# A change to a kernel

A Trainium2 kernel in raw Bass. Each change is traced through the code before it is run; then its result is given, and at the end why.

## The inputs

The reference program's inputs, by name, type and shape:

~~~text
x: float32 [16, 100, 256]
ctx_768: float32 [16, 361, 192]
L0_attn_w_qkvff: float32 [1280, 256]
L0_attn_w_gated: float32 [256, 256]
L0_attn_b_gated: float32 [256]
L0_attn_w_proj: float32 [256, 256]
L0_attn_b_proj: float32 [256]
L0_attn_gn_w: float32 [256]
L0_attn_gn_b: float32 [256]
L0_attn_w_ff: float32 [256, 512]
L0_attn_rms_w: float32 [256]
L0_xattn_Wq: float32 [256, 256]
L0_xattn_bq: float32 [256]
L0_xattn_Wk: float32 [192, 256]
L0_xattn_bk: float32 [256]
L0_xattn_Wv: float32 [192, 256]
L0_xattn_bv: float32 [256]
L0_xattn_Wo: float32 [256, 256]
L0_xattn_bo: float32 [256]
L0_ffn_Wg: float32 [8, 256]
L0_ffn_W1: float32 [8, 512, 256]
L0_ffn_W2: float32 [8, 512, 256]
L0_ffn_W3: float32 [8, 256, 512]
L1_attn_W_in: float32 [256, 4256]
L1_attn_conv_w: float32 [2176, 1, 4]
L1_attn_conv_b: float32 [2176]
L1_attn_A_log: float32 [32]
L1_attn_D_param: float32 [32]
L1_attn_dt_bias: float32 [32]
L1_attn_norm_w: float32 [2048]
L1_attn_W_out: float32 [2048, 256]
L1_xattn_Wq: float32 [256, 1024]
L1_xattn_Wk: float32 [192, 1024]
L1_xattn_Wv: float32 [192, 1024]
L1_xattn_Wo: float32 [1024, 256]
L1_xattn_bo: float32 [256]
L1_ffn_rhs: float32 [256, 256]
~~~

## The kernel

This version passes the check below. Parts that the changes do not touch are left out, as marked.

~~~python
import numpy as np
import concourse.bass as bass
from concourse import mybir
from contextlib import ExitStack
NB, T, C = 16, 100, 256
NT = NB * T
KV, CK = 361, 192
KO = (0, 120, 240)
KC = 121
EPS = 1e-5
def constants():
    f = np.float32
# ... lines 13 to 24 left out
    scale = (sv[None, :].astype(np.float64) ** power[:, None].astype(np.float64)).astype(f)
# ... lines 26 to 30 left out
    for sc in (scale, (f(1) / scale).astype(f)):
# ... lines 32 to 40 left out
class Lane:
# ... lines 42 to 52 left out
    def do(self, fn, *tokens):
        self.wait(*tokens)
        self.n += 1
        if self.eng is not None:
            fn(self.eng).then_inc(self.sem, 1)
        return (self.sem, self.n)
    def load(self, dst, src, sem, *tokens):
        self.wait(*tokens)
        sem[1] += 16
        if self.eng is not None:
            self.eng.dma_start(dst, src).then_inc(sem[0], 16)
# ... lines 64 to 71 left out
class Ring:
    def __init__(self, bufs):
        self.bufs = bufs
        self.free = [[] for _ in bufs]
        self.i = -1
    def take(self):
        self.i = (self.i + 1) % len(self.bufs)
        return self.i, self.bufs[self.i], self.free[self.i]
def build(nc, A, out):
    f32, bf16, f16, i32 = mybir.dt.float32, mybir.dt.bfloat16, mybir.dt.float16, mybir.dt.int32
    ACT, ALU, AX = mybir.ActivationFunctionType, mybir.AluOpType, mybir.AxisListType
    with ExitStack() as ctx:
# ... lines 84 to 94 left out
        def at(region, name, shape, dt=f32):
            size = int(np.prod(shape[1:])) * (2 if dt in (bf16, f16) else 4)
            o = pos[region]
            pos[region] = o + (size + 31) // 32 * 32
            assert pos[region] <= limit[region], (region, name, pos[region])
            if name not in placed:
                placed[name] = nc.alloc_sbuf_tensor_at(name, list(shape), dt, offset=base + o)
            return placed[name]
        def schedule(active, eng):
# ... lines 104 to 106 left out
            PE, V, S, G, D = lanes = [Lane(sem(f"lane{i}")[0]) for i in range(5)]
# ... lines 108 to 118 left out
            RA, RB, RC = Ring(banks[0:4]), Ring(banks[4:6]), Ring(banks[6:8])
# ... lines 120 to 130 left out
            def mm(ps, pairs, **kw):
                def fn(e):
                    for n, (l, r) in enumerate(pairs):
                        last = e.matmul(ps, l, r, start=(n == 0), stop=(n == len(pairs) - 1), **kw)
                    return last
                return fn
            def warm(n, *tokens):
                idw = ident[:, :].bitcast(bf16)
                _, pa, fa = RA.take()
                def fn(e):
                    for _ in range(n):
                        last = e.matmul(pa[:, 0:256], idw[:, 0:128], idw[:, :], start=True, stop=True)
                    return last
                fa[:] = [PE.do(fn, t_id, *fa, *tokens)]
# ... lines 145 to 192 left out
            def three(lh, ll, rh, rl):
                return [(lh, rh), (lh, rl), (ll, rh)]
# ... lines 195 to 200 left out
            def layernorm(b, r, t_r, fr_r, transposed=True, dst=None, done=None, d1=1, d2=2):
# ... lines 202 to 205 left out
                t_p = G.do(lambda e: e.tensor_tensor(st[:, 9:10], st[:, 8:9], half[0:T, 16:17], ALU.pow), t, t_half)
# ... lines 207 to 214 left out
                def turned():
# ... lines 216 to 221 left out
                    src = ps[:, 0:2 * T].rearrange("p (c t) -> p c t", c=2)
# ... lines 223 to 258 left out
            def front(g):
                bs = slice(4 * g, 4 * g + 4)
# ... lines 261 to 264 left out
                for c in range(2):
# ... lines 266 to 271 left out
                    t_xhT = S.do(lambda e, c=c, ps=ps: e.activation(xt_[:, c, :], ps[:, 0:400], ACT.Copy, scale=cols[:, c:c + 1]), t2, *fxt)
# ... lines 273 to 276 left out
                Gr.update(xt=xt_, fxt=fxt, q=q_, fq=fq)
                for w in range(2):
                    for c in range(2):
                        _, pa, fa = RA.take()
                        col = w * 256 + c * 128
                        ta = PE.do(mm(pa[:, 0:400], [(wq1[:, k, col:col + 128], xt_[:, k, :]) for k in range(2)]), t_xhT, *fa)
                        _, pb, fb = RA.take()
                        tb = PE.do(mm(pb[:, 0:400], [(wsw[:, k, col:col + 128], xt_[:, k, :]) for k in range(2)]), t_xhT, *fb)
# ... lines 285 to 288 left out
                        t1 = V.do(lambda e: e.tensor_tensor(v4(m1[:, :]), v4(pa[:, 0:400]), bc(2 * w), ALU.mult), ta, t_w1, *f1)
# ... lines 290 to 295 left out
                        yield
                Gr["t_qk"] = t3
                _, ff_, ff_free = ffT.take()
                for c in range(4):
                    _, pa, fa = RA.take()
                    col = 768 + c * 128
                    ta = PE.do(mm(pa[:, 0:400], [(wq1[:, k, col:col + 128], xt_[:, k, :]) for k in range(2)]), *fa)
                    t_ff = S.do(lambda e, pa=pa, c=c: e.activation(ff_[:, c, :], pa[:, 0:400], ACT.Gelu), ta, *ff_free)
                    fa[:] = [t_ff]
                    yield
                Gr.update(ff=ff_, ff_free=ff_free, t_ff=t_ff)
            def expand(b):
                Gr, Bt = GR[b // 4], BT[b]
                ts = slice((b % 4) * T, (b % 4) * T + T)
                _, qb_, fqb = qbd.take()
                Bt.update(qb=qb_, fqb=fqb, t_qb=G.do(lambda e: e.tensor_tensor(
                    qb_[:, :, :, :], Gr["q"][:, 0, :, ts].unsqueeze(2).to_broadcast([128, 2, 8, T]),
                    hmask[:, :].unsqueeze(1).unsqueeze(3).to_broadcast([128, 2, 8, T]), ALU.mult), Gr["t_qk"], t_id, *fqb))
            def scores(b):
                Gr, Bt = GR[b // 4], BT[b]
                xt_, q_, qb_ = Gr["xt"], Gr["q"], Bt["qb"]
                ts = slice((b % 4) * T, (b % 4) * T + T)
                _, pv, fv = RC.take()
                t = PE.do(mm(pv[0:T, 0:256], [(xt_[:, k, ts], wq1[:, k, 512:768]) for k in range(2)]), *fv)
                _, v_, fvb = vb.take()
                t_v = S.do(lambda e: e.activation(v_[:, :], pv[0:T, 0:256], ACT.Copy), t, *fvb)
                fv[:] = [t_v]
                _, pg, fg = RC.take()
                t = PE.do(mm(pg[0:T, 0:256], [(xT[:, k, b * T:b * T + T], wg1[:, k, :]) for k in range(2)]), t_xt, t_w1b, *fg)
# ... lines 325 to 328 left out
                for c in range(2):
                    for hh in range(2):
                        _, pa, fa = RA.take()
                        tp = PE.do(mm(pa[0:T, 0:400], [(q_[:, 1, c, ts], qb_[:, c, 4 * hh:4 * hh + 4, :])]), Bt["t_qb"], *fa)
                        h0 = 8 * c + 4 * hh
                        t_st = V.do(lambda e: e.tensor_tensor(
                            st_[:, h0:h0 + 4, :], pa[0:T, 0:400].rearrange("p (h t) -> p h t", h=4), decay[:, h0:h0 + 4, :], ALU.mult), tp, t_w1b, *fst)
                        fa[:] = [t_st]
                t_g = S.do(lambda e: e.activation(g_[:, :], g_[:, :], ACT.Silu), t)
# ... lines 338 to 341 left out
                Bt.update(v=v_, fvb=fvb, t_v=t_v, g=g_, fgb=fgb, t_g=t_g, st=st_, fst=fst, t_st=t_st)
            hd1 = lambda a: a.rearrange("p (h d) -> p h d", h=16)
            bch = lambda a: a.unsqueeze(2).to_broadcast([T, 16, 16])
            def values(b):
                Bt = BT[b]
                st_, v_ = Bt["st"], Bt["v"]
                _, py, fy = RB.take()
                def av(e):
                    for h in range(16):
                        last = e.matmul(py[0:T, 16 * h:16 * h + 16], st_[:, h, :], v_[:, 16 * h:16 * h + 16], start=True, stop=True)
                    return last
                t = PE.do(av, Bt["t_st"], Bt["t_v"], *fy)
# ... lines 354 to 359 left out
                t1 = V.do(lambda e: e.tensor_tensor(hd1(y_[:, 0, :]), hd1(py[0:T, 0:256]), bch(m_[:, 1, :]), ALU.subtract), t1, *fyw)
# ... lines 361 to 364 left out
                t2 = G.do(lambda e: e.tensor_tensor(m_[:, 4, :], m_[:, 3, :], half[0:T, 16:32], ALU.pow), t2)
                t3 = G.do(lambda e: e.tensor_tensor(y_[:, 2, :], Bt["g"][:, :], rows1[:, 2, :], ALU.mult), Bt["t_g"], *fyw)
                Bt.update(y=y_, fyw=fyw, m=m_, fm=fm, t2=t2, t3=t3)
            def gated(b):
# ... lines 369 to 378 left out
                t = G.do(lambda e: e.tensor_tensor(xx[:, 0, :], x[:, b, :], x[:, b, :], ALU.add), t_x, *fxx)
                Bt["xx"] = (xx, fxx, G.do(lambda e: e.tensor_tensor(xx[:, 1, :], xx[:, 0, :], rows1[:, 3, :], ALU.add), t))
            def turn1(b):
                Bt = BT[b]
                y_ = Bt["y"]
                _, pt, fpt = RB.take()
                def tr(e):
                    for c in range(2):
                        last = e.transpose(pt[:, c * T:c * T + T], y_[:, 1, c * 128:c * 128 + 128], ident[0:T, 0:T])
                    return last
                t = PE.do(tr, Bt["t_yg"], *fpt)
                Bt["fyw"][:] = [t]
                _, yt_, fyt = yTb.take()
                t_y = S.do(lambda e: e.activation(yt_[:, :, :], pt[:, 0:2 * T].rearrange("p (c t) -> p c t", c=2), ACT.Copy), t, *fyt)
                fpt[:] = [t_y]
                Bt.update(yt=yt_, fyt=fyt, t_y=t_y)
            def project(b):
                Gr, Bt = GR[b // 4], BT[b]
                ts = slice((b % 4) * T, (b % 4) * T + T)
                ff_, yt_ = Gr["ff"], Bt["yt"]
                xx, fxx, t_xx = Bt["xx"]
                _, po, fo = RC.take()
                pairs = [(ff_[:, k, ts], wf1[:, k, :]) for k in range(4)] + [(yt_[:, k, :], wp1[:, k, :]) for k in range(2)]
                t = PE.do(mm(po[0:T, 0:256], pairs), Bt["t_y"], Gr["t_ff"], *fo)
# ... lines 403 to 406 left out
                t = V.do(lambda e: e.tensor_tensor(r_[:, :], po[0:T, 0:256], xx[:, 1, :], ALU.add), t, t_xx, *fr)
# ... lines 408 to 410 left out
            warm(48)
            for _ in front(0):
                pass
            warm(48)
            expand(0)
            fr_ = iter(())
            for i in range(NB + 5):
                if i < NB:
                    if i + 1 < NB and (i + 1) % 4:
                        expand(i + 1)
                    scores(i)
                if 0 <= i - 1 < NB:
                    values(i - 1)
                if i < NB and i % 4 == 0 and i // 4 < 3:
                    fr_ = front(i // 4 + 1)
                if 0 <= i - 3 < NB:
                    turn1(i - 3)
                next(fr_, None)
                if 0 <= i - 4 < NB:
                    project(i - 4)
                if 0 <= i - 2 < NB:
                    gated(i - 2)
                next(fr_, None)
                if i < NB and i % 4 == 3 and i + 1 < NB:
                    for _ in fr_:
                        pass
                    expand(i + 1)
                tick()
            settle()
            def over():
                settle()
                toks = [q.last() for q in (PE, V, S, G)]
                for q in (V, S, G):
                    q.wait(*toks)
                return toks
            s_ctx = [sem("s_ctx0"), sem("s_ctx1")]
            def xattn(n, toks, Wq, t_wq, Wk, Wv, Wo, t_w, H, hd, scq, extra=None):
                MC = H * hd // 128
                reg = f"x{n}"
                region(reg, R0 if hd == 16 else pos["p5"], whole)
                if hd == 16:
                    ctxb = Ring([at(reg, f"ctx{n}_{i}", [96, 2, KV]) for i in range(2)])
                    QT = Ring([at(reg, f"QT{n}_{i}", [128, MC, 200]) for i in range(2)])
                    KT = Ring([at(reg, f"KT{n}_{i}", [128, MC, KV]) for i in range(2)])
                    VV = Ring([at(reg, f"VV{n}_{i}", [KC, 3, H * hd]) for i in range(2)])
                else:
                    ctxb = Ring([at(reg, f"ctx{n}_{i}", [128, 2, KV]) for i in range(2)])
                    cts = Ring([at(reg, f"cts{i}", [128, 2, 2, KV], f16) for i in range(2)])
# ... lines 459 to 467 stand in the diff
                xb = Ring([at(reg, f"xb{n}_{i}", [T, C]) for i in range(2)])
                if hd == 16:
                    Sc = Ring([at(reg, f"Sc{n}_{i}", [T, KV]) for i in range(4)])
                    qb = Ring([at(reg, f"qb{n}_{i}", [128, 2, 8, T]) for i in range(2)])
                    bvr = at(reg, f"bvr{n}", [128, C])
                    t_bv = D.load(bvr[:, :], A["bv"][:, :], sem(f"s_bv{n}"), *toks)
                bor = at(reg, f"bor{n}", [T, C])
                t_bo = D.load(bor[:, :], A["rows"][:, 5 + n, :], sem(f"s_bo{n}"), t_w, *toks)
                B = [dict() for _ in range(NB)]
                LT, LO = 4, 6
                def prep_q(b0):
                    _, q_, fq = QT.take()
                    wh, wl = Wq
                    tok = slice(b0 * T, b0 * T + 200)
                    for c in range(MC):
                        _, pa, fa = RA.take()
                        cs = slice(c * 128, c * 128 + 128)
                        t = PE.do(mm(pa[:, 0:200], [p for k in range(2) for p in xpair(k, tok, wh[:, k, cs], wl[:, k, cs])]),
                                  t_wq, t_xT1[b0], t_xT1[b0 + 1], *fa)
                        if hd == 16:
                            t = V.do(lambda e, pa=pa, c=c: e.tensor_scalar(q_[:, c, :], pa[:, 0:200], scq[:, 0:1], scq[:, 1 + c:2 + c], ALU.mult, ALU.add), t, *fq)
                        else:
                            t = S.do(lambda e: e.activation(q_[:, 0, c, :], pa[:, 0:200], ACT.Copy, scale=0.0625), t, *fq)
                            t = V.do(lambda e: e.scalar_tensor_tensor(q_[:, 1, c, :], pa[:, 0:200], 0.0625, q_[:, 0, c, :], ALU.mult, ALU.subtract), t)
                        fa[:] = [t]
                        yield
                    B[b0]["q"] = B[b0 + 1]["q"] = (q_, fq, t)
                def keys16(b):
                    i, c_, fc = ctxb.take()
                    t_c = D.load(c_[:, :, :], A["ctxT"][b], s_ctx[i], *fc, *(toks if b < 2 else ()))
                    _, k_, fk = KT.take()
                    for c in range(MC):
                        _, pa, fa = RA.take()
                        t = PE.do(mm(pa[:, 0:KV], [(Wk[:, k, c * 128:c * 128 + 128], c_[:, k, :]) for k in range(2)]), t_c, t_w, *fa)
                        t = S.do(lambda e, pa=pa, c=c: e.activation(k_[:, c, :], pa[:, 0:KV], ACT.Identity, bias=cols[:, 4 + c:5 + c]), t, *fk)
                        fa[:] = [t]
                        yield
                    t_k = t
                    _, v_, fv = VV.take()
                    for j in range(3):
                        _, pa, fa = RA.take()
                        tp = PE.do(mm(pa[0:KC, 0:256], [(c_[:, k, KO[j]:KO[j] + KC], Wv[:, k, :]) for k in range(2)]), *fa)
                        t = V.do(lambda e, pa=pa, j=j: e.tensor_tensor(v_[:, j, :], pa[0:KC, 0:256], bvr[0:KC, :], ALU.add), tp, t_bv, *fv)
                        fa[:] = [t]
                        yield
                    fc[:] = [tp]
                    B[b]["kv"] = (k_, fk, t_k, v_, fv, t)
# ... lines 515 to 521 stand in the diff
                    V.do(lambda e: e.tensor_tensor(sc[:, 7, :], sc[:, 3, :], w5c[:, 0:1], ALU.mult), t)
                    t_sg = V.do(lambda e: e.tensor_tensor(sc[:, 8, :], sc[:, 3, :], w5c[:, 1:2], ALU.mult))
                    yield
# ... lines 525 to 534 stand in the diff
                             (wm[:, ws], s_[:, 0, 1, cs]), (wm[0:64, ws], s_[0:64, 1, 1, cs])]
                        return [(r, l) for l, r in p] if w_moves else p
                    _, k_, fk = KT.take()
                    for c in range(MC):
                        _, pa, fa = RA.take()
                        t = PE.do(mm(pa[:, 0:KV], products(Wk, slice(c * 128, c * 128 + 128), slice(0, KV), False)), t, t_w, *fa)
                        t = S.do(lambda e: e.activation(k_[:, 0, c, :], pa[:, 0:KV], ACT.Copy, scale=2.0 ** -15), t, *fk)
                        t = V.do(lambda e: e.scalar_tensor_tensor(k_[:, 1, c, :], pa[:, 0:KV], 2.0 ** -15, k_[:, 0, c, :], ALU.mult, ALU.subtract), t)
                        fa[:] = [t]
                        yield
                    t_k = t
                    _, v_, fv = VV.take()
                    for j in range(3):
# ... lines 548 to 571 stand in the diff
                        _, qb_, fqb = qb.take()
                        t_q = G.do(lambda e: e.tensor_tensor(
                            qb_[:, :, :, :], q_[:, :, o:o + T].unsqueeze(2).to_broadcast([128, 2, 8, T]),
                            hmask[:, :].unsqueeze(1).unsqueeze(3).to_broadcast([128, 2, 8, T]), ALU.mult), t_q, *fqb)
                        if b % 2:
                            fq[:] = [t_q]
                        B[b].update(qb=qb_, fqb=fqb)
                    B[b].update(k=k_, fk=fk, t_k=t_k, v=v_, fv=fv, t_v=t_v, t_q=t_q, o=o)
                    _, xb_, fxb = xb.take()
                    B[b]["xb"] = (xb_, fxb, G.do(lambda e: e.tensor_tensor(xb_[:, :], x[:, b, :], bor[:, :], ALU.add), t_x1[b], t_bo, *fxb))
                    yield
                heads = [dict() for _ in range(NB * H)]
                def score(i):
                    b, h = divmod(i, H)
                    Bb, Hh = B[b], heads[i]
                    if h == 0:
                        _, Bb["st"], Bb["fst"] = st.take()
                    _, pa, fa = RA.take()
                    c = h * hd // 128
                    if hd == 16:
                        t = PE.do(mm(pa[0:T, 0:KV], [(Bb["qb"][:, c, h % 8, :], Bb["k"][:, c, :])]), Bb["t_q"], Bb["t_k"], *fa)
                    else:
                        ps_ = slice(64 * (h % 2), 64 * (h % 2) + 64)
                        qh, ql = (Bb["q"][0][ps_, m, c, Bb["o"]:Bb["o"] + T] for m in range(2))
                        t = PE.do(mm(pa[0:T, 0:KV], three(qh, ql, Bb["k"][ps_, 0, c, :], Bb["k"][ps_, 1, c, :])),
                                  Bb["t_q"], Bb["t_k"], *fa)
                    if h == H - 1:
                        Bb["fk"][:] = [t]
                        if hd == 16:
                            Bb["fqb"][:] = [t]
                        elif b % 2:
                            Bb["q"][1][:] = [t]
                    s_ = Bb["st"]
                    src = pa[0:T, 0:KV]
                    if hd == 16:
                        _, sc, fsc = Sc.take()
                        t = V.do(lambda e: e.tensor_scalar(sc[:, :], src, -1e4, 1e4, ALU.max, ALU.min), t, *fsc)
                        fa[:] = [t]
                        src = sc[:, :]
                    t_m = V.do(lambda e, src=src: e.tensor_reduce(s_[:, 0, h:h + 1], src, AX.X, ALU.max, negate=True), t,
                               *(Bb["fst"] if h == 0 else ()))
                    _, p_, fp = Pb.take()
                    if hd == 16:
                        t = S.do(lambda e, src=src: e.activation(p_[:, :], src, ACT.Exp, bias=s_[:, 0, h:h + 1], accum_out=s_[:, 1, h:h + 1]), t_m, *fp)
                    else:
                        sg = Bb["sc"][0:T, 7, :]
                        t_m = V.do(lambda e: e.tensor_scalar(s_[:, 3, h:h + 1], s_[:, 0, h:h + 1], sg, None, ALU.mult), t_m, Bb["t_sg"])
                        t = S.do(lambda e: e.activation(p_[:, :], src, ACT.Exp, bias=s_[:, 3, h:h + 1], scale=sg, accum_out=s_[:, 1, h:h + 1]), t_m, *fp)
                    if hd == 16:
                        fsc[:] = [t]
                    else:
                        fa[:] = [t]
                    Hh.update(p=p_, fp=fp, t=t)
                    Bb["t_exp"] = t
                def turn(i):
                    Hh = heads[i]
                    _, ps, fps = RB.take()
                    def fn(e):
                        for j in range(3):
                            last = e.transpose(ps[0:KC, j * T:j * T + T], Hh["p"][:, KO[j]:KO[j] + KC], ident[0:T, 0:T])
                        return last
                    t = PE.do(fn, Hh["t"], *fps)
# ... lines 634 to 643 stand in the diff
                    fps[:] = [t]
                    Hh.update(pt=pt, fpt=fpt, t_pt=t)
                def outp(i):
                    b, h = divmod(i, H)
                    Bb, Hh = B[b], heads[i]
                    per = min(H, 512 // hd)
                    if h % per == 0:
# ... lines 651 to 662 stand in the diff
                        Bb["fv"][:] = [t]
                    if h % per == per - 1:
                        h0 = h - per + 1
                        s_ = Bb["st"]
                        if h0 == 0:
                            _, Bb["on"], Bb["fon"] = On.take()
                        tr_ = V.do(lambda e: e.reciprocal(s_[:, 2, h0:h0 + per], s_[:, 1, h0:h0 + per]), heads[i]["t"])
                        on = Bb["on"]
                        t = V.do(lambda e: e.tensor_tensor(
                            on[:, h0 * hd:(h + 1) * hd].rearrange("p (h d) -> p h d", d=hd),
                            po[0:T, 0:per * hd].rearrange("p (h d) -> p h d", d=hd),
                            s_[:, 2, h0:h0 + per].unsqueeze(2).to_broadcast([T, per, hd]), ALU.mult), t, tr_, *Bb["fon"])
                        Bb["fpo"][:] = [t]
                        if h == H - 1:
                            Bb["fst"][:] = [t]
                            Bb["t_on"] = t
                def finish(b):
                    Bb = B[b]
                    on = Bb["on"]
                    _, ot, fot = OT.take()
                    for c0 in range(0, MC, 4):
# ... lines 684 to 689 left out
                        tp = PE.do(fn, Bb["t_on"], *fps)
                        src = ps[:, 0:m * T].rearrange("p (c t) -> p c t", c=m)
                        if hd == 16:
                            t = V.do(lambda e: e.tensor_copy(ot[:, c0:c0 + m, :], src), tp, *fot)
                        else:
                            t = S.do(lambda e: e.activation(ot[:, 0, c0:c0 + m, :], src, ACT.Copy), tp, *fot)
                            t = V.do(lambda e: e.tensor_tensor(ot[:, 1, c0:c0 + m, :], src, ot[:, 0, c0:c0 + m, :], ALU.subtract), t)
                        fps[:] = [t]
                    Bb["fon"][:] = [tp]
                    def close():
                        _, po, fpo = RB.take()
                        if hd == 16:
                            pairs = [(ot[:, k, :], Wo[:, k, :]) for k in range(MC)]
                        else:
                            pairs = [p for k in range(MC) for p in three(ot[:, 0, k, :], ot[:, 1, k, :], Wo[0][:, k, :], Wo[1][:, k, :])]
                        tp = PE.do(mm(po[0:T, 0:256], pairs), t, *fpo)
                        fot[:] = [tp]
                        xb_, fxb, t_xb = Bb["xb"]
                        _, r_, fr = rb.take()
                        if hd == 16:
                            tr_ = V.do(lambda e: e.tensor_tensor(r_[:, :], po[0:T, 0:256], xb_[:, :], ALU.add), tp, t_xb, *fr)
                        else:
                            tr_ = V.do(lambda e: e.scalar_tensor_tensor(r_[:, :], po[0:T, 0:256], Bb["sc"][0:T, 8, :], xb_[:, :], ALU.mult, ALU.add), tp, t_xb, *fr)
                            Bb["fsc"][:] = [tr_, Bb["t_exp"]]
                        fpo[:] = [tr_]
                        fxb[:] = [tr_]
                        layernorm(b, r_[:, :], tr_, fr, transposed=extra is None, done=extra and (lambda t: extra(b, t)), d1=2, d2=4)
                    later.append([2, close])
# ... lines 718 to 735 stand in the diff
                        for _ in range(2 if MC > 2 else 1):
                            next(todo, None)
                    if 0 <= i - LT < total:
                        turn(i - LT)
                    if 0 <= i - LO < total:
                        outp(i - LO)
                    if (i - LO - 2) % H == H - 1 and 0 <= (i - LO - 2) // H < NB:
                        finish((i - LO - 2) // H)
                    tick()
                settle()
            toks = over()
            wq2s = at("wx", "wq2s", [128, 2, 2, C], f16)
            scq = at("wx", "scq", [128, 7, 1])
            scq2 = at("wx", "scq2", [128, 3])
            for _ in (g := wrapped(scales(scq, wq2[:, :, :].rearrange("p k n -> p (k n)").unsqueeze(1), t_w2))):
                pass
            t = cut(wq2s[:, 0, :, :], wq2s[:, 1, :, :], wq2[:, :, :], scq[:, 5, :], g.result)
            t1 = V.do(lambda e: e.tensor_scalar(scq2[:, 0:1], scq[:, 6, :], 0.25, None, ALU.mult), g.result)
            t2 = V.do(lambda e: e.tensor_scalar(scq2[:, 1:3], cols[:, 2:4], 0.25, None, ALU.mult), t_id)
            V.wait(t1, t2)
# ... lines 756 to 759 left out
            wes = Ring([at("3", f"wes{i}", [128, 2, 3, 1024], f16) for i in range(2)])
            wsc = Ring([at("3", f"wsc{i}", [128, 9, 3]) for i in range(2)])
            wt = Ring([at("3", f"wt{i}", [T, NB]) for i in range(2)])
            s_we = [sem("s_we0"), sem("s_we1")]
            E_ = [dict() for _ in range(8)]
            def expert(e_):
                _, r_, fr = raw.take()
                t_l = D.load(r_[:, :, :], A["we"][e_], s_we[e_ % 2], *fr, *(toks if e_ == 0 else ()))
                yield
                yield
                yield
                _, sc, fsc = wsc.take()
                t = yield from scales(sc, r_[:, :, :], t_l, *fsc)
# ... lines 773 to 775 left out
                yield
                _, w_, fw = wes.take()
                for m in range(3):
                    t = cut(w_[:, 0, m, :], w_[:, 1, m, :], r_[:, m, :], sc[:, 5, m:m + 1], t, *fw)
                    yield
# ... lines 781 to 783 left out
                E_[e_].update(w=w_, fw=fw, sc=sc, fsc=fsc, wt=wt_, fwt=fwt, t=t, t9=t9)
            wg3 = at("3", "wg3", [128, 2, 8])
            wg3s = at("3", "wg3s", [128, 2, 2, 8], f16)
# ... lines 787 to 791 left out
            gw = at("3", "gw", [T, 10, NB, 8])
            gm = at("3", "gm", [T, 10, NB])
            acc = at("3", "acc", [T, NB, C])
# ... lines 795 to 797 left out
            for _ in g:
                pass
            t_gs = cut(wg3s[:, 0, :, :], wg3s[:, 1, :, :], wg3[:, :, :], gsc[:, 5, :], g.result)
            _, pgt, fgt = RC.take()
            def gate(e):
                for b in range(NB):
                    ps = [p for k in range(2) for p in xpair(k, slice(b * T, b * T + T), wg3s[:, 0, k, :], wg3s[:, 1, k, :], False)]
                    last = mm(pgt[0:T, 8 * b:8 * b + 8], ps)(e)
# ... lines 806 to 808 left out
            b8 = lambda i: gm[:, i, :].unsqueeze(2).to_broadcast([T, NB, 8])
            io8 = iota[:, :].unsqueeze(1).to_broadcast([T, NB, 8])
            t = V.do(lambda e: e.tensor_scalar(g8(0), pgt[0:T, 0:128].rearrange("p (b e) -> p b e", e=8), gsc[0:T, 6, :], None, ALU.mult), t)
            fgt[:] = [t]
            def first_of(src, m, idx, sel, w1, t):
                t = V.do(lambda e: e.tensor_reduce(gm[:, m, :], g8(src), AX.X, ALU.max), t)
                t = V.do(lambda e: e.tensor_tensor(g8(w1), g8(src), b8(m), ALU.is_lt), t)
# ... lines 816 to 818 left out
            def route(t):
# ... lines 820 to 822 left out
                t = V.do(lambda e: e.tensor_tensor(gm[:, 4, :], gm[:, 2, :], gm[:, 0, :], ALU.subtract), t)
                t = S.do(lambda e: e.activation(gm[:, 5, :], gm[:, 4, :], ACT.Exp), t)
# ... lines 825 to 831 left out
            for _ in e0:
                pass
            sil = Ring([at("3", f"sil{i}", [128, 400]) for i in range(3)])
            h32 = Ring([at("3", f"h32{i}", [128, 400]) for i in range(3)])
            hT = Ring([at("3", f"hT{i}", [128, 2, 4, 400], f16) for i in range(2)])
            t_acc = [None] * NB
# ... lines 838 to 840 left out
            win = at("w", "win", [128, 2, 2, 4256], f16)
# ... lines 842 to 845 left out
            def cut_win():
                for p in range(9):
# ... lines 848 to 852 left out
                    yield
                    if wd == 512:
                        sc = nsc[:, :, 4 * p:4 * p + 4]
                        src = r_[:, :, :].rearrange("p k (n c) -> p n k c", n=4)
                        parts = [(4 * p + m, 128 * m, 128) for m in range(4)]
                        t = V.do(lambda e: e.tensor_reduce(sc[:, 0, :], src, AX.XY, ALU.max, apply_absolute_value=True), t_l)
# ... lines 859 to 863 left out
                    t = G.do(lambda e: e.partition_all_reduce(sc[:, 1, :], sc[:, 0, :], 128, bass.bass_isa.ReduceOp.max), t)
                    yield
# ... lines 866 to 870 left out
                    for m, o, w in parts:
                        W_[m] = cut(win[:, 0, :, c0 + o:c0 + o + w], win[:, 1, :, c0 + o:c0 + o + w], r_[:, :, o:o + w], nsc[:, 5, m:m + 1], t, *(toks if p == 0 else ()))
                        if m % 2:
                            yield
                    fr[:] = [W_[m]]
            def up(u):
# ... lines 877 to 880 left out
                tok = slice(g * 400, g * 400 + 400)
                for m in range(4):
                    col = lambda k, m=m: slice(k * 512 + m * 128, k * 512 + m * 128 + 128)
                    _, p1, f1 = RA.take()
                    ta = PE.do(mm(p1[:, 0:400], [p for k in range(2) for p in xpair(k, tok, w_[:, 0, 0, col(k)], w_[:, 1, 0, col(k)])]), X["t"], *f1)
                    _, p2, f2 = RA.take()
                    tb = PE.do(mm(p2[:, 0:400], [p for k in range(2) for p in xpair(k, tok, w_[:, 0, 1, col(k)], w_[:, 1, 1, col(k)])]), *f2)
                    _, s_, fs = sil.take()
                    t1 = S.do(lambda e: e.activation(s_[:, :], p1[:, 0:400], ACT.Silu, scale=sc[:, 6, 0:1]), ta, *fs)
                    f1[:] = [t1]
                    _, a_, fa_ = h32.take()
                    t2 = V.do(lambda e: e.scalar_tensor_tensor(a_[:, :], p2[:, 0:400], sc[:, 7, 0:1], s_[:, :], ALU.mult, ALU.mult), t1, tb, *fa_)
                    f2[:] = [t2]
                    fs[:] = [t2]
                    t3 = S.do(lambda e: e.activation(h_[:, 0, m, :], a_[:, :], ACT.Copy), t2, *fh)
                    t4 = V.do(lambda e: e.tensor_tensor(h_[:, 1, m, :], a_[:, :], h_[:, 0, m, :], ALU.subtract), t3)
                    fa_[:] = [t4]
                    yield
                hs[u] = (h_, fh, t4)
            def down(u):
# ... lines 901 to 904 left out
                for bb in range(4):
                    b = 4 * g + bb
                    _, po, fo = (RB, RC)[bb % 2].take()
                    pairs = []
                    for k in range(4):
                        ks = slice(k * 256, k * 256 + 256)
                        pairs += three(h_[:, 0, k, bb * T:bb * T + T], h_[:, 1, k, bb * T:bb * T + T], w_[:, 0, 2, ks], w_[:, 1, 2, ks])
                    tp = PE.do(mm(po[0:T, 0:256], pairs), t_h, *fo)
                    src, after = (x, t_x1[b]) if e_ == 0 else (acc, t_acc[b])
                    t_acc[b] = V.do(lambda e: e.scalar_tensor_tensor(
                        acc[:, b, :], po[0:T, 0:256], wt_[:, b:b + 1], src[:, b, :], ALU.mult, ALU.add), tp, X["t9"], after)
# ... lines 916 to 919 left out
                    yield
                fh[:] = [tp]
                if g == 3:
                    X["fw"][:] = [tp]
                    X["fsc"][:] = [tp, t_acc[b], t_h]
                    X["fwt"][:] = [t_acc[b]]
            nxt, wcut = iter(()), cut_win()
            warm(40, E_[0]["t"])
            for u in range(len(units) + 1):
                if u < len(units) and u % 4 == 0:
                    for _ in nxt:
                        pass
# ... lines 932 to 982 left out
            def steps():
                _, pd, fd = RC.take()
                def dtp(e):
                    for b in range(NB):
                        ps = [p for k in range(2) for p in xpair(k, slice(b * T, b * T + T), win[:, 0, k, 4224:4256], win[:, 1, k, 4224:4256], False)]
                        last = mm(pd[0:T, 32 * b:32 * b + 32], ps)(e)
# ... lines 989 to 992 left out
                hb = lambda a: a.unsqueeze(1).to_broadcast([T, NB, 32])
                t = V.do(lambda e: e.scalar_tensor_tensor(b3(0), pd[0:T, 0:512].rearrange("p (b h) -> p b h", h=32), nsc[0:T, 6, 33:34], hb(hrow[:, 1, :]), ALU.mult, ALU.add), t, t_w4)
                fd[:] = [t]
                t = S.do(lambda e: e.activation(r3(1), r3(0), ACT.Abs), t)
                t = S.do(lambda e: e.activation(r3(1), r3(1), ACT.Exp, scale=-1.0), t)
                ta = S.do(lambda e: e.activation(arow[:, 0, :], hrow[:, 0, :], ACT.Exp), t_w4)
                ta = V.do(lambda e: e.tensor_scalar(arow[:, 1, :], arow[:, 0, :], -1.0, None, ALU.mult), ta)
                t = V.do(lambda e: e.tensor_scalar(w512[:, 0, :], r3(1), 1.0, None, ALU.add), t)
                tl = S.do(lambda e: e.activation(r3(2), w512[:, 0, :], ACT.Ln), t)
# ... lines 1002 to 1007 left out
            for i in range(3):
                t_pad = G.do(lambda e, i=i: e.memset(xp.bufs[i][:, :, 0:3], 0.0))
            U = [dict() for _ in range(8)]
            SB = [dict() for _ in range(NB)]
            def inproj(u):
                _, xc, fxc = xcT.take()
                tok = slice(u * 200, u * 200 + 200)
                U[u].update(xc=xc, fxc=fxc)
                for c in [16] + list(range(16)):
                    _, pa, fa = RA.take()
                    col = 2048 + c * 128
                    t = PE.do(mm(pa[:, 0:200], [p for k in range(2) for p in xpair(k, tok, win[:, 0, k, col:col + 128], win[:, 1, k, col:col + 128])]),
                              W_[16 + c], t_xT1[2 * u], t_xT1[2 * u + 1], *fa)
                    _, xp_, fxp = xp.take()
                    t = S.do(lambda e: e.activation(xp_[:, :, 3:103], pa[:, 0:200].rearrange("p (b t) -> p b t", b=2), ACT.Copy, scale=nsc[:, 6, 16 + c:17 + c]), t, t_pad, *fxp)
# ... lines 1023 to 1029 left out
                    yield
                    t = S.do(lambda e: e.activation(xc[:, c, :], cv_[:, 1, :], ACT.Silu), t, *fxc)
                    fcv[:] = [t]
                    if c == 16:
                        _, ct, fct = cT.take()
                        t_ct = V.do(lambda e: e.tensor_copy(ct[:, :], xc[64:128, 16, :]), t, *fct)
                        U[u].update(ct=ct, fct=fct, t_ct=t_ct)
# ... lines 1037 to 1043 left out
            def decays(b):
                Uu, Sb = U[b // 2], SB[b]
                o = (b % 2) * T
                ts = slice(o, o + T)
                xc, ct = Uu["xc"], Uu["ct"]
                _, pg, fg = RB.take()
                tp = PE.do(mm(pg[0:T, 0:T], [(xc[0:64, 16, ts], ct[:, ts])]), Uu["t_ct"], Uu["t_xc"], *fg)
# ... lines 1051 to 1057 left out
                for p in range(4):
# ... lines 1059 to 1061 left out
                    for q in range(2):
                        h0 = 8 * p + 4 * q
                        _, ps, fps = RA.take()
                        tp = PE.do(mm(ps[0:T, 0:400], [(tri[:, 0, :], a_[:, 4 * q:4 * q + 4, :])]), t_av, *fps)
                        t = S.do(lambda e: e.activation(M_[:, h0:h0 + 4, :], ps[0:T, 0:400].rearrange("p (h t) -> p h t", h=4), ACT.Exp), tp, *fM)
# ... lines 1067 to 1079 left out
                        yield
# ... lines 1081 to 1083 left out
                Sb.update(xd=xd_, fxd=fxd, t_xd=t_xd, M=M_, fM=fM, t_M=t_M)
            def outputs(u):
                Uu, Sa, Sc_ = U[u], SB[2 * u], SB[2 * u + 1]
                tok = slice(u * 200, u * 200 + 200)
# ... lines 1088 to 1091 left out
                def zchunk(c):
                    _, pa, fa = RA.take()
                    cs = slice(c * 128, c * 128 + 128)
                    t = PE.do(mm(pa[:, 0:200], [p for k in range(2) for p in xpair(k, tok, win[:, 0, k, cs], win[:, 1, k, cs])]), W_[c], *fa)
                    _, z_, fz = zr.take()
                    t = S.do(lambda e: e.activation(z_[:, :], pa[:, 0:200], ACT.Silu, scale=nsc[:, 6, c:c + 1]), t, *fz)
# ... lines 1098 to 1121 left out
                def square(c):
                    y_, fy, t, q_, fq = Y[c]
                    Y[c].append(S.do(lambda e: e.activation(q_[:, :], y_[:, :], ACT.Square), t, *fq))
                def ochunk(c):
                    y_, fy, t_y, q_, fq, t_q = Y[c]
                    def fn(e):
                        for bb, po in ((0, po0), (1, po1)):
                            last = e.matmul(po[0:T, 0:256], y_[:, bb * T:bb * T + T], wout[:, c, :], start=(c == 0), stop=(c == 15), skip_group_check=True)
                        for bb, po in ((0, po0), (1, po1)):
                            last = e.matmul(po[0:T, 256:257], q_[:, bb * T:bb * T + T], ones[:, :], start=False, stop=(c == 15), skip_group_check=True)
# ... lines 1132 to 1136 left out
                for c in range(16 + 3):
# ... lines 1138 to 1145 left out
                    yield
                for bb, po, fo in ((0, po0, fo0), (1, po1, fo1)):
                    b = 2 * u + bb
                    _, s_, frs = rs.take()
                    t = V.do(lambda e: e.tensor_scalar(s_[:, 0:1], po[0:T, 256:257], 1.0 / 2048, EPS, ALU.mult, ALU.add), tp, *frs)
                    t_p = G.do(lambda e: e.tensor_tensor(s_[:, 1:2], s_[:, 0:1], half[0:T, 16:17], ALU.pow), t)
                    Uu[bb] = (po, fo, s_, frs, t_p)
            def close4(b):
                po, fo, s_, frs, t_p = U[b // 2][b % 2]
                _, r_, fr = rb.take()
                t = V.do(lambda e: e.scalar_tensor_tensor(r_[:, :], po[0:T, 0:256], s_[:, 1:2], x[:, b, :], ALU.mult, ALU.add), t_p, *fr)
                fo[:] = [t]
                frs[:] = [t]
                layernorm(b, r_[:, :], t, fr, d1=2, d2=4)
            def run(*gens):
                gens = [g for g in gens if g is not None]
                while gens:
                    for g in list(gens):
                        if next(g, "end") == "end":
                            gens.remove(g)
                    tick()
            warm(40, *t_xT1)
# ... lines 1168 to 1174 stand in the diff
                    spread(2 * u + 2, 1, G)
                    spread(2 * u + 3, 0, G)
                    spread(2 * u + 3, 1, G)
                run(inproj(u + 1) if u < 7 else None, outputs(u))
                later.append([1, lambda u=u: close4(2 * u)])
                later.append([2, lambda u=u: close4(2 * u + 1)])
            settle()
            toks = over()
            pos["w"] = W0
            wq5 = at("w", "wq5", [128, 2, 2, 1024], f16)
            wk5 = at("w", "wk5", [128, 3, 1024], f16)
            wv5 = at("w", "wv5", [128, 3, 1024], f16)
            wo5 = at("w", "wo5", [128, 2, 8, C], f16)
            region("5r", whole - 33024, whole)
            raw5 = [at("5r", f"raw5{i}", [128, 2048]) for i in range(4)]
            sc5 = at("5r", "sc5", [128, 7, 4])
            region("p5", R0, whole)
            w5c = at("p5", "w5c", [128, 4])
            t5 = []
            for m, name in enumerate(("wk5", "wv5", "wq5", "wo5")):
                t = D.load(raw5[m][:, :], A[name].rearrange("p k n -> p (k n)"), sem(f"s_w5{m}"), *toks)
                t5.append(t)
            tr5 = []
            for m in range(4):
                g = wrapped(scales(sc5[:, :, m:m + 1], raw5[m][:, :].unsqueeze(1), t5[m]))
                for _ in g:
                    pass
                tr5.append(g.result)
            k1024 = lambda a: a.rearrange("p (k n) -> p k n", k=2)
            def halves(w, r, m):
                up = sc5[:, 5, m:m + 1]
                t = S.do(lambda e: e.activation(w[:, 0:3:2, :], k1024(r[:, :]), ACT.Copy, scale=up), tr5[m])
                V.do(lambda e: e.scalar_tensor_tensor(w[:, 1, :], r[:, 0:1024], up, w[:, 0, :], ALU.mult, ALU.subtract), t)
                return V.do(lambda e: e.scalar_tensor_tensor(w[64:128, 2, :], r[64:128, 1024:2048], sc5[64:128, 5, m:m + 1], w[64:128, 2, :], ALU.mult, ALU.subtract), t)
# ... lines 1209 to 1232 left out
            for k in range(2):
                t1 = V.do(lambda e, k=k: e.tensor_scalar(qw[:, k, :], rT[:, k, :], rm[:, 2, k:k + 1], MAGIC, ALU.mult, ALU.add), t)
                t2 = V.do(lambda e, k=k: e.tensor_scalar(qw[:, k, :], qw[:, k, :], MAGIC, 127.0, ALU.subtract, ALU.min), t1)
# ... lines 1236 to 1248 left out
            def fsc(e):
# ... lines 1250 to 1252 left out
            tp = PE.do(fsc, t, *fps)
            t_srow = V.do(lambda e: e.tensor_copy(srow[:, :], ps[0:T, 0:256]), tp)
            fps[:] = [t_srow]
            sc6 = at("p5", "sc6", [T, 4, NB])
# ... lines 1257 to 1261 left out
            def int8(b, t_n):
# ... lines 1263 to 1267 left out
                def quant():
                    t = V.do(lambda e: e.tensor_scalar(q_[:, :], x[:, b, :], sc6[:, 2, b:b + 1], 127.0, ALU.mult, ALU.min), t_s, *fq)
                    t = V.do(lambda e: e.tensor_scalar(q_[:, :], q_[:, :], -127.0, MAGIC, ALU.max, ALU.add), t)
                    t = V.do(lambda e: e.tensor_scalar(qb_[:, :], q_[:, :], MAGIC, None, ALU.subtract), t, *fqb)
                    fq[:] = [t]
                    def turn():
# ... lines 1274 to 1282 left out
                        t2 = S.do(lambda e: e.activation(qt[:, :, :], ps[:, 0:T].bitcast(bf16).rearrange("p (c t) -> p c t", c=2), ACT.Copy), tp, *fqt)
                        fps[:] = [t2]
                        def product():
                            _, po, fo = RB.take()
                            tp = PE.do(mm(po[0:T, 0:256], [(qt[:, k, :], wb[:, k, :]) for k in range(2)]), t2, t_wb, *fo)
                            fqt[:] = [tp]
                            _, r_, fr = rb.take()
                            t = V.do(lambda e: e.scalar_tensor_tensor(r_[:, :], po[0:T, 0:256], sc6[:, 1, b:b + 1], srow[:, :], ALU.mult, ALU.mult), tp, t_srow, *fr)
# ... lines 1291 to 1319 left out
def layout(i):
# ... lines 1321 to 1327 left out
    a["ctxT"] = np.ascontiguousarray(f["ctx_768"].transpose(0, 2, 1).reshape(NB, 2, 96, KV).transpose(0, 2, 1, 3))
# ... lines 1329 to 1362 left out
    a["ctxD"] = np.ascontiguousarray(f["ctx_768"].transpose(0, 2, 1)[:, rows].reshape(NB, 2, 128, KV).transpose(0, 2, 1, 3))
# ... lines 1364 to 1366 left out
def kernel(**inputs):
    import concourse.bacc as _bacc
    from concourse import mybir as _mybir
    from concourse.bass_utils import run_bass_kernel_spmd as _run
# ... lines 1371 to 1380 left out
~~~

## The check

Each version is built for the chip and then run in the instruction-level simulator with its race detector on. The run must end, and the outputs must be finite and agree with the reference within bounds. A version can fail by a data race, a semaphore race, a deadlock, NaN or inf, wrong values, a read of memory that it has not written, or a refusal by the build. The simulator fills memory that was never written with NaN and refuses most reads of bytes that still belong to an earlier tile. The race detector takes semaphore waits and drains, with what follows from them, as order. Queue order serves between TensorE's matmuls and transposes, except in the row-tile case below; on another engine it does not order a compute instruction's write after an earlier compute instruction's read, whatever the distance. It also counts as data races, when nothing orders them, two engines on one PSUM bank and 32-partition quadrant, reads included; two matmuls from different row tiles of one tiling mode into one bank and quadrant; and two Pool instructions in which different Q7 cores both read or both write the same 16 partitions, the cores being counted from each operand's start partition. A wait on an engine's compute instruction covers its earlier compute instructions. Most reads of SBUF or PSUM bytes last written under another tensor's name are refused, padding included.

## Change 1, to the kernel above

~~~diff
--- before.py
+++ after.py
@@ -459,9 +459,9 @@
                     csc = Ring([at(reg, f"csc{i}", [128, 10, 1]) for i in range(3)])
                     QT = Ring([at(reg, f"QT{n}_{i}", [128, 2, MC, 200], f16) for i in range(2)])
                     KT = Ring([at(reg, f"KT{n}_{i}", [128, 2, MC, KV], f16) for i in range(2)])
-                    VV = Ring([at(reg, f"VV{n}_{i}", [KC, 2, 3, H * hd], f16) for i in range(2)])
+                    VV = Ring([at(reg, f"VV{n}_{i}", [KC, 3, H * hd]) for i in range(2)])
                 Pb = Ring([at(reg, f"P{n}_{i}", [T, KV]) for i in range(6)])
-                PT = Ring([at(reg, f"PT{n}_{i}", [KC, 3, T]) if hd == 16 else at(reg, f"PT{n}_{i}", [KC, 2, 3, T], f16) for i in range(4)])
+                PT = Ring([at(reg, f"PT{n}_{i}", [KC, 3, T]) for i in range(4)])
                 st = Ring([at(reg, f"st{n}_{i}", [T, 4, 16]) for i in range(2)])
                 On = Ring([at(reg, f"On{n}_{i}", [T, H * hd]) for i in range(2)])
                 OT = Ring([at(reg, f"OT{n}_{i}", [128, MC, T]) if hd == 16 else at(reg, f"OT{n}_{i}", [128, 2, MC, T], f16) for i in range(2)])
@@ -515,7 +515,7 @@
                 def load64(b):
                     i, c_, fc = ctxb.take()
                     B[b]["ctx"] = (c_, fc, D.load(c_[:, :, :], A["ctxD"][b], s_ctx[i], *fc, *(toks if b < 2 else ())))
-                def keys64(b):
+                def cut64(b):
                     c_, fc, t_c = B[b]["ctx"]
                     _, sc, fsc = csc.take()
                     t = yield from scales(sc, c_[:, :, :].rearrange("p k n -> p (k n)").unsqueeze(1), t_c, *fsc)
@@ -525,10 +525,11 @@
                     _, s_, fs = cts.take()
                     t = cut(s_[:, 0, :, :], s_[:, 1, :, :], c_[:, :, :], sc[:, 5, :], t, *fs)
                     fc[:] = [t]
+                    B[b].update(cs=s_, fcs=fs, t_cs=t, sc=sc, fsc=fsc, t_sg=t_sg)
                     if b + 1 < NB:
                         load64(b + 1)
-                    yield
-                    yield
+                def keys64(b):
+                    s_, fs, t = (B[b][n] for n in ("cs", "fcs", "t_cs"))
                     def products(w, ws, cs, w_moves):
                         wh, wl, wm = w
                         p = [(wh[:, ws], s_[:, 0, 0, cs]), (wl[:, ws], s_[:, 0, 0, cs]), (wh[:, ws], s_[:, 1, 0, cs]),
@@ -548,24 +549,22 @@
                         for n0 in (0, 512):
                             _, pa, fa = RA.take()
                             tp = PE.do(mm(pa[0:KC, 0:512], products(Wv, slice(n0, n0 + 512), slice(KO[j], KO[j] + KC), True)), *fa)
-                            t = S.do(lambda e: e.activation(v_[:, 0, j, n0:n0 + 512], pa[0:KC, 0:512], ACT.Copy, scale=2.0 ** -15), tp, *fv)
-                            t = V.do(lambda e: e.scalar_tensor_tensor(v_[:, 1, j, n0:n0 + 512], pa[0:KC, 0:512], 2.0 ** -15, v_[:, 0, j, n0:n0 + 512], ALU.mult, ALU.subtract), t)
+                            t = V.do(lambda e: e.tensor_scalar(v_[:, j, n0:n0 + 512], pa[0:KC, 0:512], 2.0 ** -15, None, ALU.mult), tp, *fv)
                             fa[:] = [t]
                             yield
                     fs[:] = [tp]
-                    B[b].update(kv=(k_, fk, t_k, v_, fv, t), sc=sc, fsc=fsc, t_sg=t_sg)
+                    B[b]["kv"] = (k_, fk, t_k, v_, fv, t)
                 def prep(b):
                     if b % 2 == 0:
                         yield from prep_q(b)
                     if hd == 64:
                         yield from keys64(b)
+                        if b + 1 < NB:
+                            yield from cut64(b + 1)
                     else:
                         yield from keys16(b)
                     k_, fk, t_k, v_, fv, t = B[b]["kv"]
-                    if hd == 64:
-                        t_v = G.do(lambda e: e.memset(v_[0:1, :, 1:3, :].bitcast(f32), 0.0), t)
-                    else:
-                        t_v = G.do(lambda e: e.memset(v_[0:1, 1:3, :], 0.0), t)
+                    t_v = G.do(lambda e: e.memset(v_[0:1, 1:3, :], 0.0), t)
                     q_, fq, t_q = B[b]["q"]
                     o = (b % 2) * T
                     if hd == 16:
@@ -634,10 +633,7 @@
                     Hh["fp"][:] = [t]
                     _, pt, fpt = PT.take()
                     src = ps[0:KC, 0:3 * T].rearrange("p (j t) -> p j t", j=3)
-                    if hd == 64:
-                        t = S.do(lambda e: e.activation(pt[:, 0, :, :], src, ACT.Copy), t, *fpt)
-                        t = V.do(lambda e: e.tensor_tensor(pt[:, 1, :, :], src, pt[:, 0, :, :], ALU.subtract), t)
-                    elif i % 4 != 3:
+                    if hd == 64 or i % 4 != 3:
                         t = S.do(lambda e: e.activation(pt[:, :, :], src, ACT.Copy), t, *fpt)
                     else:
                         t = V.do(lambda e: e.tensor_copy(pt[:, :, :], src), t, *fpt)
@@ -651,12 +647,7 @@
                         _, Bb["po"], Bb["fpo"] = RC.take()
                     po = Bb["po"]
                     o = (h % per) * hd
-                    hs_ = slice(h * hd, h * hd + hd)
-                    if hd == 16:
-                        pairs = [(Hh["pt"][:, j, :], Bb["v"][:, j, hs_]) for j in range(3)]
-                    else:
-                        pairs = [p for j in range(3) for p in three(Hh["pt"][:, 0, j, :], Hh["pt"][:, 1, j, :], Bb["v"][:, 0, j, hs_], Bb["v"][:, 1, j, hs_])]
-                    t = PE.do(mm(po[0:T, o:o + hd], pairs),
+                    t = PE.do(mm(po[0:T, o:o + hd], [(Hh["pt"][:, j, :], Bb["v"][:, j, h * hd:h * hd + hd]) for j in range(3)]),
                               Hh["t_pt"], Bb["t_v"], *Bb["fpo"])
                     Hh["fpt"][:] = [t]
                     if h == H - 1:
@@ -718,18 +709,18 @@
                 todo = iter(())
                 if hd == 64:
                     load64(0)
+                    for _ in cut64(0):
+                        pass
                 for _ in prep(0):
                     pass
                 warm(40, B[0]["t_q"], B[0]["t_v"])
                 total = NB * H
-                start = LO if hd == 16 else 1
+                start = LO if hd == 16 else 3
                 for i in range(total + 12):
                     if i < total:
                         if i % H == 0:
                             for _ in todo:
                                 pass
-                        if i % H == H // 2:
-                            warm((32))
                         if i % H == start and i // H + 1 < NB:
                             todo = prep(i // H + 1)
                         score(i)
@@ -1168,7 +1159,6 @@
             run(inproj(0))
             t_dt0, t_dt = steps()
             for u in range(8):
-                warm(32)
                 run(decays(2 * u), decays(2 * u + 1))
                 if u < 7:
                     spread(2 * u + 2, 0, G)
~~~

### Trace

1. Hunks in order.
- Buffers: `VV` for hd 64 goes from f16 `[KC, 2, 3, 1024]` to fp32 `[KC, 3, 1024]`. `PT` goes from f16 `[KC, 2, 3, T]` to fp32 `[KC, 3, T]`.
- `keys64` is split. `cut64(b)` holds scales, `csc`, `cts` and the next load. `keys64(b)` holds the K and V products.
- V evacuation becomes one `tensor_scalar` on V. `prep(b)` runs `cut64(b + 1)` after `keys64(b)`. The memset uses one fp32 form.
- `turn` does one S copy for hd 64. `outp` uses three fp32 pairs for both widths.
- `cut64(0)` runs up front, `start` is 3 for hd 64, `warm((32))` is removed, and `warm(32)` is removed from the `u` loop.

2. Space. Old VV is 2·3·1024·2 = 12288 bytes and new is 3·1024·4 = 12288. Old PT is 2·3·100·2 = 1200 and new is 3·100·4 = 1200. No later offset in the region moves, so neither the `limit` assert nor the overlap with `raw5` changes.

3. Operands. `v_[:, j, n0:n0 + 512]` is [121, 512] fp32 in SBUF, written by V from one PSUM input of 512 fp32, one bank. `tensor_scalar(..., 2.0 ** -15, None, ALU.mult)` has the same form as other calls in the file. The Pool memset touches SBUF only. In `outp`, lhsT is `pt[:, j, :]` [121, 100] and rhs is `v[:, j, h*64:h*64+64]`, both fp32, the pairing hd 16 already uses. With per = 8, o runs 0, 64, ..., 448, so the output ends at column 512. Legal.

4. Values. KO is 0, 120, 240 and KC is 121, so rows 120 and 240 appear twice. Chunk 1 row 0 and chunk 2 row 0 are the duplicates, and `v_[0:1, 1:3, :]` zeroes exactly those. The sum p·v was made of three split products and is now one fp32 product per chunk with the same 2^-15. Precision does not fall.

5. Does the memset wait for enough? `t` from `B[b]["kv"]` is the last V write of `v_` (j = 2, n0 = 512), and it covers the earlier V writes. Each V write waits `tp` and `*fv`. `outp` waits `t_v` and `t_pt`. RAW and WAW on `v_` are ordered.

6. Is `fv` set before it is read? Slot b%2 was last used by b-2. `Bb["fv"][:] = [t]` runs at h = 15 of b-2, which is i - 6 = 16(b-1) - 1, offset 5 of batch b-1. `prep(b)` starts at offset 3 with two `next` calls per trip. For odd b there is no `prep_q`, and K yields 8 times, so `VV.take()` falls in the 9th `next`, at offset 7. For even b, 8 more yields come first. Offset 7 is later than 5, so the token is the right one. `KT.take()` for odd b is at offset 3, and `fk` of b-2 was set when its head 15 was scored, before batch b-1 began.

7. `csc` is now taken one batch earlier. Are three slots still enough? `cut64(b + 1)` takes slot (b+1)%3, last held by b-2, and `fsc` of b-2 is set inside `close`. `finish(b-2)` is at i - 8 = 16(b-1) - 1, offset 7 of batch b-1, and it appends `[2, close]`. The printed part omits `tick`. Counting from the tick of offset 7, a delay of 2 ends at offset 8 or, on the slow reading, 9. For odd b, `cut64(b + 1)` starts after 8 + 6 = 14 yields, in the 15th `next`: offset 3 + 7 = 10. Even b is at least four trips later, at offset 14. So `*fsc` holds `[tr_, t_exp]` of b-2 under either reading. First reuse is b = 2: `cut64(3)` takes slot 0 at offset 14 of batch 1, and `close(0)` ran near offset 8. The old start of 1 would have put odd b at offset 8, before that trip's tick, so the 3 matters here.

8. `sc` of b: `score` reads rows 7 and `close` reads row 8. `t_exp` waits `t_m`, a V token, so `fsc` covers both engines' reads.

9. `cts` has two slots. `cut64(b + 1)` takes slot (b+1)%2, used by `keys64(b-1)`. `fs[:] = [tp]` at the end of `keys64(b-1)` precedes it in the code, and `keys64(b)` has finished by then. First trips: `cut64(0)` slot 0, `keys64(0)`, `cut64(1)` slot 1, `keys64(1)`, `cut64(2)` slot 0 waiting `tp` of `keys64(0)`. In `keys64` the first K product waits `t_cs`, and the V products follow on PE after that wait.

10. `ctxb` and semaphores. `cut64(0)` issues `load64(1)` and `cut64(1)` issues `load64(2)`, on `s_ctx[0]` after `fc = [t]` of `cut64(0)`, whose chain waited for the first load. Only one load per semaphore is in flight. For b = 15 both guards `b + 1 < NB` stop the next cut and load, and `B[b]["ctx"]` always exists before `cut64(b)`.

11. `cut64(0)` now precedes `prep_q(0)`. Could the V read of `w5c` lose its order? Its writer and the body of `scales` are left out. The same pattern in `cut_win` goes V reduce, G `partition_all_reduce`, then later V work. If `scales` does the same, a G wait on V covers V's earlier writes, and the V wait on G orders the read. D also waited `t_w` for `bor` before `load64(0)`. Nothing printed breaks it.

12. Pool neighbours. `partition_all_reduce` of b+1 now stands before the memset and xb add of b with no wait between. They touch different buffers, and the visible operands start at partition 0, so a core's 16 partitions are the same in each. The Trainium skill warns only when an instruction reads what another core wrote just before, and the memset and the add read nothing of the all-reduce.

13. `turn`: S copies after PE's token. `fps[:] = [t]` and `t_pt` are that S token, and `fpt` is waited by the S write. The removed V subtraction has no other waiter.

14. Removed warms. Each took one RA bank, waited its tokens and left its own. Ring order shifts, but every taker still waits its slot's list. `zchunk` has no xT token, yet `inproj(0)` and `warm(40, *t_xT1)` made PE wait for it. No reader uses bytes a warm wrote. The parts of `decays` and `outputs` left out cannot be checked.

15. Deadlock: every token comes from an instruction traced earlier, so no cycle can form. The end of batch drains `todo`, so `kv`, `t_q` and `t_sg` exist before `score(16b)`.

16. Weighing: no fault found. The riskiest new access is the earlier reuse of a `csc` slot in `cut64(b + 1)`, closed by `Bb["fsc"][:] = [tr_, Bb["t_exp"]]`, reached by offset 8 or 9 against the take at offset 10. The omitted `tick`, `scales` and `w5c` lines leave a small doubt. The forecast is a pass.

Verdict before the run: it passes the check (chance of passing: 87 in 100).

### Result

The version passed the check.

## Why change 1 passed

A near version failed with a data race:

~~~text
RaceCondition: Single-core race (core 0)
WRITE(VV1_1_11316) without proper synchronization with prior op READ(VV1_1_11316) which is PE instruction #10116, but this WRITE is only synchronized with PE instructions through #10112.
Prior Instruction I-12185 :  PE Matmult out=[dt.float32@bank6_set+448:[[512, 100], [1, 64]]] in=[dt.float32@VV1_1_11316_set+960:[[3072, 121], [1, 64]], dt.float32@PT1_3_11326_set:[[300, 121], [1, 100]]] start_tensor_calc=True stop_tensor_calc=False tile_size=(128, 128) tile_position=(0, 0) 
[cut]
~~~

From that version to this one:

~~~diff
--- before.py
+++ after.py
@@ -716,5 +716,5 @@
                 warm(40, B[0]["t_q"], B[0]["t_v"])
                 total = NB * H
-                start = LO if hd == 16 else 1
+                start = LO if hd == 16 else 3
                 for i in range(total + 12):
                     if i < total:
~~~

The easiest place to break is the reuse of a `VV` slot, because the V write waits only for `tp` and the `*fv` tokens present when it is traced. The token for batch b-2 is stored by `Bb["fv"][:] = [t]` in `outp` at head 15. That is offset 5 of batch b-1, and the `next(todo, None)` calls of a trip come before its `outp`.

For odd b, `prep(b)` has no `prep_q`, and `keys64` no longer starts with the scales and the two bare `yield` lines. After 8 K yields, the first V write falls in the 9th `next`. With `start` 3 that is offset 7, so the list is fresh.

With `start` 1 it is offset 5, before that trip's `outp`. The near version's message fits: the prior read is `VV1_1` at +960, so h = 15, and its output is at +448, so o = 448. Slot 1 belongs to odd batches. The write is ordered only through PE #10112, short of #10116. The message does not print the writing instruction. It is likely the `tensor_scalar` into `v_[:, j, n0:n0 + 512]`.

The earlier kernel also had `start` 1, but its scale and cut yields delayed the V writes. The code fixes the offsets. That a write needs a wait covering the earlier read comes from the message and the check.

On a chip. No chip run of this version is shown, and a pass in the simulator leaves that open.

The trace in hindsight. Step 6 decided it: 9th `next`, offset 7, against `fv` stored at offset 5. It did not count `start` 1 for `VV`, where the same call lands on offset 5 ahead of that trip's `outp`. Step 7 tied the 3 to `csc` instead, and step 16 ranked that reuse as riskiest. Its count holds (offset 8 against 10), but the printed message names `VV1_1`. That `csc` would also race at `start` 1 is not shown by any run.

Steps 7, 11 and 14 rested on left-out lines: `tick`, the body of `scales`, the writer of `w5c`, and parts of `decays` and `outputs`. The pass settles these doubts for the simulator only.

To carry over. When stages or yields are removed ahead of a ring write in an interleaved generator, recount for each ring the trip of its take and write against the trip, and the place within the trip, where the previous user's release token is stored. Do this for odd and even batches separately.
